# Input-load semaphores of a fused cross-attention and mixture-of-experts kernel, and removal of an unused Scalar-engine step semaphore

A Trainium2 kernel in raw Bass, reviewed for correctness before it was run.

## The reference

~~~python
import numpy as np
import jax
import jax.numpy as jnp
def _softmax(x, axis=-1):
    return jax.nn.softmax(x, axis=axis)
def _gelu(x):
    return jax.nn.gelu(x, approximate=True)
def _silu(x):
    return jax.nn.silu(x)
def _sigmoid(x):
    return jax.nn.sigmoid(x)
def _layernorm(x, axis=-1, eps=1e-05):
    m = jnp.mean(x, axis=axis, keepdims=True)
    v = jnp.var(x, axis=axis, keepdims=True)
    return (x - m) / jnp.sqrt(v + eps)
def _scatter_add(tgt, idx, src, axis=0):
    return tgt.at[idx].add(src)
def _segment_sum(src, seg, n):
    return jax.ops.segment_sum(src, seg, n)
kernel_name = 'mk_xattn_ffn_d1_seqx_r4_184825'
def setup_inputs(seed: int=0):
    np.random.seed(seed)
    _w = jnp.asarray
    def _rec_inputs():
        import jax
        import jax.numpy as jnp
        _rk = jax.random.key(seed)
        x = -0.000125 + 0.9999 * jax.random.normal(jax.random.fold_in(_rk, 1), (2, 512, 1024), jnp.float32)
        _lenS = 512 - jax.random.randint(jax.random.fold_in(_rk, 7), (2,), 0, max(1, 512 // 4) + 1, jnp.int32)
        _lenS2 = 1024 - jax.random.randint(jax.random.fold_in(_rk, 8), (2,), 0, max(1, 1024 // 4) + 1, jnp.int32)
        _ctx_4096P = jax.random.normal(jax.random.fold_in(_rk, 11), (2, 16, 1024), jnp.float32)
        _ctx_4096c = jax.random.dirichlet(jax.random.fold_in(_rk, 511), 0.3 * jnp.ones((16,), jnp.float32), (2, 1024))
        _ctx_4096t = jnp.einsum('bsk,bkd->bsd', _ctx_4096c, _ctx_4096P)
        _ctx_4096t = _ctx_4096t * jax.lax.rsqrt(jnp.mean(jnp.square(_ctx_4096t)) + 1e-12) * 0.953939
        ctx_4096 = -5.72187e-05 + 0.999849 * (_ctx_4096t + 0.3 * jax.random.normal(jax.random.fold_in(_rk, 611), (2, 1024, 1024), jnp.float32))
        return (x, ctx_4096)
    x, ctx_4096 = _rec_inputs()
    def _L0_xattn_setup():
        import jax, jax.numpy as jnp
        import numpy as np
        QMIN = 0.0
        QMAX = 255.0
        def fake_quant(x, scale, zp):
            s = scale.reshape(())
            z = zp.reshape(())
            q = jnp.clip(jnp.round(x / s + z), QMIN, QMAX)
            return (q - z) * s
        key = jax.random.key(seed)
        k1, k2 = jax.random.split(key)
        B, M, K, N = (4, 512, 1024, 1024)
        x1 = jax.random.normal(k1, (B, M, K), dtype=jnp.float32)
        x2 = jax.random.normal(k2, (B, K, N), dtype=jnp.float32)
        x1_scale = jnp.full((1,), 8.0 / 255.0, dtype=jnp.float32)
        x1_zp = jnp.full((1,), 128.0, dtype=jnp.float32)
        x2_scale = jnp.full((1,), 8.0 / 255.0, dtype=jnp.float32)
        x2_zp = jnp.full((1,), 128.0, dtype=jnp.float32)
        return {'x1': x1, 'x2': x2, 'x1_scale': x1_scale, 'x1_zp': x1_zp, 'x2_scale': x2_scale, 'x2_zp': x2_zp}
    _L0_xattn_all = _L0_xattn_setup()
    _L0_xattn_in = {k: v for k, v in _L0_xattn_all.items() if k in ('x1_scale', 'x1_zp', 'x2_scale', 'x2_zp')}
    del _L0_xattn_all
    def _L0_ffn_setup():
        import jax, jax.numpy as jnp
        import numpy as np
        B, S, D = (4, 512, 1024)
        NUM_EXPERTS, TOP_K = (3, 2)
        def _expert_outputs(h, w1, b1, w2, b2):
            pre = jnp.einsum('bsd,edf->ebsf', h, w1) + b1[:, None, None, :]
            act = jnp.stack([jnp.tanh(pre[0]), jax.nn.gelu(pre[1], approximate=False), jax.nn.silu(pre[2])])
            return jnp.einsum('ebsf,efd->ebsd', act, w2) + b2[:, None, None, :]
        key = jax.random.key(seed)
        ks = jax.random.split(key, 8)
        scale_in = 1.0 / np.sqrt(D)
        scale_gate = 1.0 / np.sqrt(D + 1)
        return {'h': jax.random.normal(ks[0], (B, S, D), dtype=jnp.float32), 'gate_w': jax.random.uniform(ks[1], (D + 1, NUM_EXPERTS), minval=-scale_gate, maxval=scale_gate, dtype=jnp.float32), 'gate_b': jnp.zeros((NUM_EXPERTS,), dtype=jnp.float32), 'w1': jax.random.uniform(ks[2], (NUM_EXPERTS, D, D), minval=-scale_in, maxval=scale_in, dtype=jnp.float32), 'b1': jnp.zeros((NUM_EXPERTS, D), dtype=jnp.float32), 'w2': jax.random.uniform(ks[3], (NUM_EXPERTS, D, D), minval=-scale_in, maxval=scale_in, dtype=jnp.float32), 'b2': jnp.zeros((NUM_EXPERTS, D), dtype=jnp.float32)}
    _L0_ffn_all = _L0_ffn_setup()
    _L0_ffn_in = {k: v for k, v in _L0_ffn_all.items() if k in ('gate_w', 'gate_b', 'w1', 'b1', 'w2', 'b2')}
    del _L0_ffn_all
    return {'x': x, 'ctx_4096': ctx_4096, 'L0_xattn_x1_scale': _L0_xattn_in['x1_scale'], 'L0_xattn_x1_zp': _L0_xattn_in['x1_zp'], 'L0_xattn_x2_scale': _L0_xattn_in['x2_scale'], 'L0_xattn_x2_zp': _L0_xattn_in['x2_zp'], 'L0_ffn_gate_w': _L0_ffn_in['gate_w'], 'L0_ffn_gate_b': _L0_ffn_in['gate_b'], 'L0_ffn_w1': _L0_ffn_in['w1'], 'L0_ffn_b1': _L0_ffn_in['b1'], 'L0_ffn_w2': _L0_ffn_in['w2'], 'L0_ffn_b2': _L0_ffn_in['b2']}
def reference(x, ctx_4096, L0_xattn_x1_scale, L0_xattn_x1_zp, L0_xattn_x2_scale, L0_xattn_x2_zp, L0_ffn_gate_w, L0_ffn_gate_b, L0_ffn_w1, L0_ffn_b1, L0_ffn_w2, L0_ffn_b2):
    import jax
    import jax.numpy as jnp
    def _L0_xattn_ref(x1, x2, x1_scale, x1_zp, x2_scale, x2_zp):
        import jax, jax.numpy as jnp
        import numpy as np
        QMIN = 0.0
        QMAX = 255.0
        def fake_quant(x, scale, zp):
            s = scale.reshape(())
            z = zp.reshape(())
            q = jnp.clip(jnp.round(x / s + z), QMIN, QMAX)
            return (q - z) * s
        q1 = fake_quant(x1, x1_scale, x1_zp)
        q2 = fake_quant(x2, x2_scale, x2_zp)
        return jnp.matmul(q1, q2)
    def _L0_ffn_ref(h, gate_w, gate_b, w1, b1, w2, b2):
        import jax, jax.numpy as jnp
        import numpy as np
        B, S, D = (4, 512, 1024)
        NUM_EXPERTS, TOP_K = (3, 2)
        def _expert_outputs(h, w1, b1, w2, b2):
            pre = jnp.einsum('bsd,edf->ebsf', h, w1) + b1[:, None, None, :]
            act = jnp.stack([jnp.tanh(pre[0]), jax.nn.gelu(pre[1], approximate=False), jax.nn.silu(pre[2])])
            return jnp.einsum('ebsf,efd->ebsd', act, w2) + b2[:, None, None, :]
        b, s, d = h.shape
        vision_len = int(s * 0.3)
        text_strength = jnp.mean(jnp.abs(h[:, vision_len:, :]), axis=(1, 2), keepdims=True)
        vision_strength = jnp.mean(jnp.abs(h[:, :vision_len, :]), axis=(1, 2), keepdims=True)
        modality_ratio = text_strength / (vision_strength + 1e-08)
        modality_ratio = jnp.broadcast_to(modality_ratio, (b, s, 1))
        router_input = jnp.concatenate([h, modality_ratio], axis=-1)
        gate_logits = router_input @ gate_w + gate_b
        gate_scores = jax.nn.softmax(gate_logits, axis=-1)
        top_val, top_idx = jax.lax.top_k(gate_scores, TOP_K)
        top_val = top_val / (jnp.sum(top_val, axis=-1, keepdims=True) + 1e-08)
        expert_out = _expert_outputs(h, w1, b1, w2, b2)
        moe_out = jnp.zeros_like(h)
        batch_idx = jnp.arange(b)
        for i in range(TOP_K):
            j = top_idx[:, 0, i]
            out_i = expert_out[j, batch_idx]
            moe_out = moe_out + top_val[..., i:i + 1] * out_i
        return moe_out
    x = x + _L0_xattn_ref(_layernorm(x, axis=-1), ctx_4096, L0_xattn_x1_scale, L0_xattn_x1_zp, L0_xattn_x2_scale, L0_xattn_x2_zp)
    x = x + _L0_ffn_ref(_layernorm(x, axis=-1), L0_ffn_gate_w, L0_ffn_gate_b, L0_ffn_w1, L0_ffn_b1, L0_ffn_w2, L0_ffn_b2)
    return x
_drawn_inputs = setup_inputs
def setup_inputs(seed=0):
    import zlib
    import numpy as np
    out = dict(_drawn_inputs(seed))
    spreads = {'L0_ffn_gate_b': (0.0, 0.8), 'L0_ffn_b1': (0.0, 0.8), 'L0_ffn_b2': (0.0, 2.0)}
    factors = {'L0_ffn_gate_w': 8.0, 'L0_ffn_w1': 8.0, 'L0_ffn_w2': 8.0}
    for name, (base, spread) in spreads.items():
        noise = np.random.default_rng([zlib.crc32(name.encode()), seed]).standard_normal(out[name].shape)
        drawn = base * np.exp(spread * noise) if base else spread * noise
        out[name] = jnp.asarray(drawn.astype(out[name].dtype))
    for name, factor in factors.items():
        out[name] = (out[name] * factor).astype(out[name].dtype)
    return out
~~~

## The kernel before

This version failed with a semaphore race:

~~~text
SemaphoreRace: DVE (I-1137) waits for semaphore $100 x_in0 >= 16, which can be met by SP (I-105) (incremented it to 16) and also by SP (I-109) (incremented it to 32): on hardware the wait may pass after either.
~~~

~~~python
from contextlib import ExitStack
import concourse.bass as bass
from concourse import mybir
B, S, D = 2, 512, 1024
KC = 1024
P = 128
NE = 3
TOP_K = 2
VISION = int(S * 0.3)
LN_EPS = 1e-5
QC = 128.0
TT = S // P
KT = D // P
H = D // 2
PAIRS = B * TOP_K
UNITS = 4
CH = 4
RAW = 8
CTXN = B * KT
ALU = mybir.AluOpType
ACT = mybir.ActivationFunctionType
AX = mybir.AxisListType
F32 = mybir.dt.float32
F32R = mybir.dt.float32r
BF16 = mybir.dt.bfloat16
U8 = mybir.dt.uint8
I32 = mybir.dt.int32
EXPERT_ACT = [ACT.Tanh, ACT.Gelu, ACT.Silu]
def build(nc, x, ctx_in, s1, z1, s2, z2, gate_w, gate_b, w1, b1, w2, b2, out):
    x_v = x.rearrange("b (t p) d -> (b t) p d", p=P)
    out_v = out.rearrange("b (t p) d -> (b t) p d", p=P)
    ctx_v = ctx_in.rearrange("b (k p) n -> (b k) p n", p=P)
    w1_v = w1.rearrange("e (k p) n -> p (e k) n", p=P)
    w2_v = w2.rearrange("e (k p) n -> p (e k) n", p=P)
    b1_v = b1.rearrange("e (f p) -> (e f) p", p=P)
    with ExitStack() as st:
        at = [(nc.sbuf_base + 63) // 64 * 64]
        def sb(name, shape, dt, offset=None):
            size = {F32: 4, F32R: 4, I32: 4, BF16: 2, U8: 1}[dt]
            for n in shape[1:]:
                size *= n
            here = at[0] if offset is None else offset
            if offset is None:
                at[0] += (size + 31) // 32 * 32
            return nc.alloc_sbuf_tensor_at(name, shape, dt, offset=here)
        def sem(name):
            return st.enter_context(nc.semaphore(name))
        w_hi, w_lo = [], []
        w_slot = []
        for i in range(2):
            w_slot.append(at[0])
            w_hi.append(sb(f"w_hi{i}", [P, KT, H], F32R))
            w_lo.append(sb(f"w_lo{i}", [P, KT, H], F32R))
        raw = sb("raw", [P, RAW, D], F32)
        xres = sb("xres", [P, B * TT, D], F32)
        hT_hi = sb("hT_hi", [P, KT, S], F32R)
        hT_lo = sb("hT_lo", [P, KT, S], F32R)
        act_at = at[0]
        act_hi = sb("act_hi", [P, KT, S], F32R)
        act_lo = sb("act_lo", [P, KT, S], F32R)
        hbuf = sb("hbuf", [P, 2, D], F32)
        b2row = hbuf[:, 0, :]
        scratch = sb("scratch", [P, 2, H], F32)
        ctxq = [sb(f"ctxq{b}", [P, KT, D], BF16, act_at + b * KT * D * 2) for b in range(B)]
        o = w_slot[1]
        q1T = sb("q1T", [P, KT, S], BF16, o); o += KT * S * 2
        q1 = sb("q1", [P, TT, D], BF16, o); o += TT * D * 2
        q1u = sb("q1u", [P, 2, D], U8, o); o += 2 * D
        ctxu = sb("ctxu", [P, 4, D], U8, o); o += 4 * D
        ybuf = sb("ybuf", [P, 2, D], F32, o); o += 2 * D * 4
        ident = sb("ident", [P, P], F32)
        ident_b = sb("ident_b", [P, P], BF16)
        ones = sb("ones", [P, P], F32)
        ones_b = sb("ones_b", [P, P], BF16)
        vis_text = sb("vis_text", [P, 2, TT], F32)
        gw = sb("gw", [P, KT, 4], F32)
        gw_hi = sb("gw_hi", [P, KT, 4], F32R)
        gw_lo = sb("gw_lo", [P, KT, 4], F32R)
        gw_last = sb("gw_last", [P, NE], F32)
        gb = sb("gb", [P, NE], F32)
        b1n = sb("b1n", [NE * KT, P], F32)
        b1T = sb("b1T", [P, NE * KT], F32)
        qp = sb("qp", [P, 4], F32)
        qc = sb("qc", [P, 8], F32)
        inv1, inv2, s12, d1, d2, c1, cd, kd = (qc[:, i:i + 1] for i in range(8))
        bn = sb("bn", [P, TT, 2, 6], F32)
        mv = sb("mv", [P, TT, 2], F32)
        var = sb("var", [P, TT], F32)
        std = sb("std", [P, TT], F32)
        rt = sb("rt", [P, 3, TT], F32)
        rstd = sb("rstd", [P, TT], F32)
        rowsum = sb("rowsum", [P, B * TT], F32)
        rterm = sb("rterm", [P, B * TT], F32)
        absum = sb("absum", [P, B * TT], F32)
        vt = sb("vt", [P, 2, TT], F32)
        vts = sb("vts", [P, 2], F32)
        ratio = sb("ratio", [P, 3], F32)
        gbias = sb("gbias", [P, NE], F32)
        lg = sb("lg", [P, NE, TT], F32)
        ex = sb("ex", [P, NE, TT], F32)
        sc = sb("sc", [P, NE, TT], F32)
        sel = sb("sel", [P, 8, TT], F32)
        pick = sb("pick", [1, 8], F32)
        expert = sb("expert", [1, PAIRS], I32)
        gate = sb("gate", [P, PAIRS * TT], F32)
        ps = st.enter_context(nc.psum_tensor("ps", [P, 8, 512], F32))
        x_in = [sem(f"x_in{t}") for t in range(TT)]
        raw_in = [sem(f"raw_in{i}") for i in range(RAW)]
        small_in = sem("small_in")
        b2_in = sem("b2_in")
        raw_done = sem("raw_done")
        const_ready = sem("const_ready")
        qc_ready = sem("qc_ready")
        gw_ready = sem("gw_ready")
        dve_step = sem("dve_step")
        act_step = sem("act_step")
        var_ready = sem("var_ready")
        std_ready = sem("std_ready")
        q1u_ready = sem("q1u_ready")
        q1_ready = sem("q1_ready")
        q1T_ps = sem("q1T_ps")
        q1T_ready = sem("q1T_ready")
        ctxq_ready = sem("ctxq_ready")
        attn_done = sem("attn_done")
        rterm_ready = sem("rterm_ready")
        col_ready = sem("col_ready")
        xcol_ready = sem("xcol_ready")
        y_ready = sem("y_ready")
        x1_ready = sem("x1_ready")
        h_ready = sem("h_ready")
        hT_ps = sem("hT_ps")
        hT_hi_ready = sem("hT_hi_ready")
        hT_lo_ready = sem("hT_lo_ready")
        abs_ready = sem("abs_ready")
        vt_ready = sem("vt_ready")
        ratio_ps = sem("ratio_ps")
        logit_ps = sem("logit_ps")
        exp_in = sem("exp_in")
        exp_ready = sem("exp_ready")
        sel_ready = sem("sel_ready")
        b1T_ps = sem("b1T_ps")
        b1T_ready = sem("b1T_ready")
        w_hi_ready = sem("w_hi_ready")
        g1_done = sem("g1_done")
        act_ready = sem("act_ready")
        act_lo_ready = sem("act_lo_ready")
        g2_done = sem("g2_done")
        y2_done = sem("y2_done")
        b2_used = sem("b2_used")
        out_done = sem("out_done")
        SMALL = 8
        def raw_chunk(n):
            return raw[:, n, :].rearrange("p (k n) -> p k n", k=2)
        block = st.enter_context(nc.Block())
        @block.sync
        def _(sp):
            for b in range(B):
                for t in range(TT):
                    sp.dma_start(xres[:, b * TT + t, :], x_v[b * TT + t]).then_inc(x_in[t], 16)
            for c in range(CTXN):
                if c >= RAW:
                    sp.wait_ge(raw_done, c - RAW + 1)
                sp.dma_start(raw[:, c % RAW, :], ctx_v[c]).then_inc(raw_in[c % RAW], 16)
            with sp.Fori(0, PAIRS) as p:
                sp.wait_ge(sel_ready, p + 1)
                e = sp.value_load(expert[0:1, bass.ds(p, 1)], min_val=0, max_val=NE - 1)
                for j in range(UNITS):
                    w_v = w1_v if j < 2 else w2_v
                    for g in range(CH):
                        n = CH * j + g
                        sp.wait_ge(raw_done, p * (UNITS * CH) + (CTXN + n - RAW + 1))
                        sp.dma_start(raw_chunk(n % RAW),
                                     w_v[:, bass.ds(e * KT + 2 * g, 2), (j % 2) * H:(j % 2 + 1) * H],
                                     ).then_inc(raw_in[n % RAW], 16)
                    if j == 0:
                        sp.wait_ge(b2_used, p * TT)
                        sp.dma_start(b2row, b2[bass.ds(e, 1), :].to_broadcast([P, D])).then_inc(b2_in, 16)
        @block.gpsimd
        def _(pool):
            nc.gpsimd.memset(ones[:], 1.0).then_inc(const_ready, 1)
            nc.gpsimd.memset(ones_b[:], 1.0).then_inc(const_ready, 1)
            nc.gpsimd.memset(gw[:], 0.0).then_inc(const_ready, 1)
            pool.wait_ge(const_ready, 3)
            nc.gpsimd.affine_select(out=ident[:], in_=ones[:], compare_op=ALU.is_equal, fill=0.0, base=0,
                                    pattern=[[-1, P]], channel_multiplier=1).then_inc(const_ready, 1)
            nc.gpsimd.affine_select(out=ident_b[:], in_=ones_b[:], compare_op=ALU.is_equal, fill=0.0, base=0,
                                    pattern=[[-1, P]], channel_multiplier=1).then_inc(const_ready, 1)
            nc.gpsimd.affine_select(out=vis_text[:, 0, :], in_=ones[:, 0:TT], compare_op=ALU.is_ge, fill=0.0,
                                    base=VISION - 1, pattern=[[-P, TT]], channel_multiplier=-1
                                    ).then_inc(const_ready, 1)
            nc.gpsimd.affine_select(out=vis_text[:, 1, :], in_=ones[:, 0:TT], compare_op=ALU.is_ge, fill=0.0,
                                    base=-VISION, pattern=[[P, TT]], channel_multiplier=1
                                    ).then_inc(const_ready, 1)
            for b in range(B):
                for k in range(KT):
                    c = b * KT + k
                    pool.wait_ge(raw_done, c + 1)
                    nc.gpsimd.tensor_scalar(ctxq[b][:, k, :], ctxu[:, c % 4, :], -QC, 1.0, ALU.add, ALU.mult
                                            ).then_inc(ctxq_ready, 1)
                for t in range(TT):
                    if t == 0:
                        pool.wait_ge(col_ready, 2 * b + 2)
                    pool.wait_ge(q1u_ready, b * TT + t + 1)
                    xt = xres[:, b * TT + t, :]
                    nc.gpsimd.tensor_tensor(xt, xt, scratch[:].rearrange("p a n -> p (a n)"), ALU.add
                                            ).then_inc(xcol_ready, 1)
            for b in range(B):
                for m in range(2 * TT):
                    pool.wait_ge(y2_done, (TOP_K * b + TOP_K - 1) * 2 * TT + m + 1)
                    t, c = b * TT + m % TT, (m // TT) * H
                    pool.dma_start(out_v[t, :, c:c + H], xres[:, t, c:c + H]).then_inc(out_done, 16)
            pool.wait_ge(out_done, 16 * B * 2 * TT)
        @block.scalar
        def _(act):
            with nc.allow_non_contiguous_dma(reason="small operands"):
                act.dma_start(qp[:, 0:1], s1.to_broadcast([P, 1])).then_inc(small_in, 16)
                act.dma_start(qp[:, 1:2], z1.to_broadcast([P, 1])).then_inc(small_in, 16)
                act.dma_start(qp[:, 2:3], s2.to_broadcast([P, 1])).then_inc(small_in, 16)
                act.dma_start(qp[:, 3:4], z2.to_broadcast([P, 1])).then_inc(small_in, 16)
                act.wait_ge(const_ready, 3)
                act.dma_start(gw[:, :, 0:NE], gate_w[0:D, :].rearrange("(k p) e -> p k e", p=P)
                              ).then_inc(small_in, 16)
                act.dma_start(gw_last[:], gate_w[D:D + 1, :].to_broadcast([P, NE])).then_inc(small_in, 16)
                act.dma_start(gb[:], gate_b.rearrange("(a e) -> a e", a=1).to_broadcast([P, NE])
                              ).then_inc(small_in, 16)
                act.dma_start(b1n[:], b1_v).then_inc(small_in, 16)
            def sqrt_var(i):
                act.wait_ge(var_ready, i)
                nc.scalar.activation(std[:], var[:], ACT.Sqrt).then_inc(std_ready, 1)
            def quant_ctx(c):
                act.wait_ge(raw_in[c % RAW], 16 * (c // RAW + 1))
                if c >= 4:
                    act.wait_ge(ctxq_ready, c - 3)
                nc.scalar.activation(ctxu[:, c % 4, :], raw[:, c % RAW, :], ACT.Identity,
                                     bias=qp[:, 3:4], scale=inv2).then_inc(raw_done, 1)
            def centre_q1(b, t):
                act.wait_ge(q1u_ready, b * TT + t + 1)
                if b:
                    act.wait_ge(q1T_ps, t + 1)
                nc.scalar.activation(q1[:, t, :], q1u[:, t % 2, :], ACT.Copy, bias=-QC,
                                     accum_out=rowsum[:, b * TT + t:b * TT + t + 1]).then_inc(q1_ready, 1)
            def load_q1T(b, t):
                act.wait_ge(q1T_ps, b * TT + t + 1)
                nc.scalar.activation(q1T[:, :, t * P:(t + 1) * P],
                                     ps[:, 6 + t % 2, :].bitcast(BF16).rearrange("p (k s) -> p k s", k=KT),
                                     ACT.Copy).then_inc(q1T_ready, 1)
            def col_term(b):
                act.wait_ge(attn_done, 5 * b + 3)
                if b:
                    act.wait_ge(xcol_ready, b * TT)
                    act.wait_ge(abs_ready, b * TT)
                    act.wait_ge(act_step, b * TT)
                for c in range(2):
                    nc.scalar.activation(scratch[:, c, :], ps[:, 4 + c, :], ACT.Copy, scale=c1
                                         ).then_inc(col_ready, 1)
            def attn_out(b, t):
                if t == 0:
                    act.wait_ge(rterm_ready, b + 1)
                act.wait_ge(attn_done, 5 * b + (t + 1 if t < 2 else t + 2))
                i = b * TT + t
                if i >= 2:
                    act.wait_ge(x1_ready, i - 1)
                for c in range(2):
                    nc.scalar.activation(ybuf[:, t % 2, c * H:(c + 1) * H], ps[:, 2 * (t % 2) + c, :],
                                         ACT.Identity, bias=rterm[:, i:i + 1], scale=s12).then_inc(y_ready, 1)
            def split_h(b, t):
                i = b * TT + t
                act.wait_ge(h_ready, i + 1)
                if i:
                    act.wait_ge(act_step, i)
                nc.scalar.activation(scratch[:].rearrange("p a n -> p (a n)"), hbuf[:, t % 2, :], ACT.Abs,
                                     accum_out=absum[:, i:i + 1]).then_inc(abs_ready, 1)
                act.wait_ge(hT_ps, i + 1)
                for c in range(2):
                    nc.scalar.activation(hT_hi[:, 4 * c:4 * c + 4, t * P:(t + 1) * P],
                                         ps[:, 4 + 2 * (t % 2) + c, :].rearrange("p (k s) -> p k s", k=4),
                                         ACT.Copy).then_inc(hT_hi_ready, 1)
            def gate_exp(b):
                act.wait_ge(exp_in, b + 1)
                nc.scalar.activation(ex[:], lg[:], ACT.Exp).then_inc(exp_ready, 1)
            act.wait_ge(qc_ready, 1)
            sqrt_var(1)
            quant_ctx(0)
            for t in range(TT):
                centre_q1(0, t)
                quant_ctx(t + 1)
                load_q1T(0, t)
            for k in range(TT + 1, KT):
                quant_ctx(k)
            sqrt_var(2)
            for t in range(TT):
                centre_q1(1, t)
            col_term(0)
            for t in range(TT):
                attn_out(0, t)
            for t in range(TT):
                load_q1T(1, t)
            sqrt_var(3)
            for t in range(TT):
                split_h(0, t)
                quant_ctx(KT + 2 * t)
                quant_ctx(KT + 2 * t + 1)
            gate_exp(0)
            def w_hi_chunk(n_of_p, p, n):
                u, g = n // CH, n % CH
                act.wait_ge(raw_in[n % RAW], p * (16 * UNITS * CH // RAW) + 16 * (CTXN // RAW + n // RAW + 1))
                if g == 0 and n_of_p is not None:
                    act.wait_ge(*n_of_p)
                nc.scalar.activation(w_hi[u % 2][:, 2 * g:2 * g + 2, :], raw_chunk(n % RAW), ACT.Copy
                                     ).then_inc(w_hi_ready, 1)
            for g in range(CH):
                w_hi_chunk(None, 0, g)
            col_term(1)
            for t in range(TT):
                attn_out(1, t)
            with act.Fori(0, B) as b:
                for s in range(TOP_K):
                    p = b * TOP_K + s
                    e = act.value_load(expert[0:1, bass.ds(p, 1)], min_val=0, max_val=NE - 1)
                    for ee in range(NE):
                        with act.If(e == ee):
                            for f in range(KT):
                                j, g = f // TT, f % TT
                                if j == 0:
                                    if s == 0:
                                        free = (g2_done, p * KT) if g == 0 else None
                                    else:
                                        free = (g2_done, p * KT)
                                else:
                                    free = (g1_done, p * KT + TT)
                                w_hi_chunk(free, p, CH * (j + 1) + g)
                                act.wait_ge(g1_done, p * KT + f + 1)
                                if f >= 2:
                                    act.wait_ge(act_lo_ready, p * KT + f - 1)
                                bias = b1T[:, ee * KT + f:ee * KT + f + 1]
                                nc.scalar.activation(scratch[:, f % 2, :], ps[:, f % 2, :], EXPERT_ACT[ee],
                                                     bias=bias)
                                nc.scalar.activation(act_hi[:, f, :], ps[:, f % 2, :], EXPERT_ACT[ee],
                                                     bias=bias).then_inc(act_ready, 1)
                    for g in range(CH):
                        w_hi_chunk((g1_done, p * KT + 2 * TT), p, CH * 3 + g)
                        if s == 1:
                            pass
                    if s == 0:
                        for g in range(CH):
                            w_hi_chunk((g2_done, p * KT + TT), p, CH * 4 + g)
                    else:
                        with act.If(b == 0):
                            sqrt_var(4)
                            for t in range(TT):
                                split_h(1, t)
                            gate_exp(1)
                            for g in range(CH):
                                w_hi_chunk((g2_done, 2 * KT - TT), 1, CH * 4 + g)
        @block.vector
        def _(dve):
            steps = [0]
            def then(ins):
                steps[0] += 1
                ins.then_inc(dve_step, 1)
                dve.wait_ge(dve_step, steps[0])
            V = nc.vector
            def tile_stats(b, t, src):
                for c in range(2):
                    last = V.bn_stats(bn[:, t, c, :], src[:, c * H:(c + 1) * H])
                then(last)
                then(V.bn_aggr(mv[:, t, :], bn[:, t].rearrange("p a s -> p (a s)")))
            def var_out():
                V.tensor_scalar(var[:], mv[:, :, 1], LN_EPS, None, ALU.add).then_inc(var_ready, 1)
            def rsqrt(i):
                dve.wait_ge(std_ready, i)
                then(V.reciprocal(rt[:, 0, :], std[:]))
                then(V.tensor_tensor(rt[:, 1, :], rt[:, 0, :], var[:], ALU.mult))
                then(V.tensor_tensor(rt[:, 2, :], rt[:, 1, :], rt[:, 0, :], ALU.mult))
                then(V.tensor_scalar(rt[:, 1, :], rt[:, 2, :], -0.5, 1.5, ALU.mult, ALU.add))
                then(V.tensor_tensor(rstd[:], rt[:, 1, :], rt[:, 0, :], ALU.mult))
            def norm(b, t, src):
                return V.tensor_scalar(hbuf[:, t % 2, :], src, mv[:, t, 0:1], rstd[:, t:t + 1],
                                       ALU.subtract, ALU.mult)
            def x_stats(b):
                for t in range(TT):
                    dve.wait_ge(x_in[t], 16 * (b + 1))
                    tile_stats(b, t, xres[:, b * TT + t, :])
                if b:
                    dve.wait_ge(std_ready, b)
                var_out()
            def q1_codes(b, t):
                i = b * TT + t
                then(norm(b, t, xres[:, i, :]))
                if i >= 2:
                    dve.wait_ge(q1_ready, i - 1)
                V.tensor_scalar(q1u[:, t % 2, :], hbuf[:, t % 2, :], inv1, qp[:, 1:2], ALU.mult, ALU.add
                                ).then_inc(q1u_ready, 1)
            def row_term(b):
                a = b * TT
                dve.wait_ge(q1_ready, a + TT)
                then(V.tensor_scalar(rterm[:, a:a + TT], rowsum[:, a:a + TT], d2, cd, ALU.mult, ALU.add))
                V.tensor_scalar(rterm[:, a:a + TT], rterm[:, a:a + TT], s12, None, ALU.mult
                                ).then_inc(rterm_ready, 1)
            def attn_add(b, t):
                i = b * TT + t
                dve.wait_ge(y_ready, 2 * i + 2)
                dve.wait_ge(xcol_ready, i + 1)
                V.tensor_tensor(xres[:, i, :], ybuf[:, t % 2, :], xres[:, i, :], ALU.add).then_inc(x1_ready, 1)
                dve.wait_ge(x1_ready, i + 1)
                tile_stats(b, t, xres[:, i, :])
            def h_tile(b, t):
                i = b * TT + t
                if t >= 2:
                    dve.wait_ge(hT_ps, i - 1)
                    dve.wait_ge(abs_ready, i - 1)
                norm(b, t, xres[:, i, :]).then_inc(h_ready, 1)
            def h_lo(b, t):
                i = b * TT + t
                for c in range(2):
                    dve.wait_ge(hT_hi_ready, 2 * i + c + 1)
                    V.tensor_tensor(hT_lo[:, 4 * c:4 * c + 4, t * P:(t + 1) * P],
                                    ps[:, 4 + 2 * (t % 2) + c, :].rearrange("p (k s) -> p k s", k=4),
                                    hT_hi[:, 4 * c:4 * c + 4, t * P:(t + 1) * P].bitcast(F32),
                                    ALU.subtract).then_inc(hT_lo_ready, 1)
            def choose(b):
                dve.wait_ge(abs_ready, (b + 1) * TT)
                ab = absum[:, b * TT:(b + 1) * TT]
                V.tensor_tensor(vt[:, 0, :], vis_text[:, 0, :], ab, ALU.mult).then_inc(vt_ready, 1)
                V.tensor_tensor(vt[:, 1, :], vis_text[:, 1, :], ab, ALU.mult).then_inc(vt_ready, 1)
                dve.wait_ge(ratio_ps, b + 1)
                then(V.tensor_reduce(vts[:], ps[:, 1, 0:2 * TT].rearrange("p (a t) -> p a t", a=2), AX.X, ALU.add))
                then(V.tensor_scalar(ratio[:, 0:1], vts[:, 0:1], 1.0 / (VISION * D), 1e-8, ALU.mult, ALU.add))
                then(V.reciprocal(ratio[:, 1:2], ratio[:, 0:1]))
                then(V.tensor_scalar(ratio[:, 2:3], vts[:, 1:2], 1.0 / ((S - VISION) * D), ratio[:, 1:2],
                                     ALU.mult, ALU.mult))
                then(V.scalar_tensor_tensor(out=gbias[:], in0=gw_last[:], scalar=ratio[:, 2:3], in1=gb[:],
                                            op0=ALU.mult, op1=ALU.add))
                dve.wait_ge(logit_ps, b + 1)
                lps = ps[:, 0, 0:4 * TT].rearrange("p (t e) -> p e t", e=4)
                for e in range(NE):
                    last = V.tensor_scalar(sc[:, e, :], lps[:, e, :], gbias[:, e:e + 1], None, ALU.add)
                then(last)
                top, low, mid, a, c = (sel[:, i, :] for i in range(5))
                then(V.tensor_tensor(a, sc[:, 0, :], sc[:, 1, :], ALU.max))
                then(V.tensor_tensor(top, a, sc[:, 2, :], ALU.max))
                for e in range(NE):
                    last = V.tensor_tensor(lg[:, e, :], sc[:, e, :], top, ALU.subtract)
                last.then_inc(exp_in, 1)
                dve.wait_ge(exp_ready, b + 1)
                then(V.tensor_tensor(a, ex[:, 0, :], ex[:, 1, :], ALU.add))
                then(V.tensor_tensor(c, a, ex[:, 2, :], ALU.add))
                then(V.reciprocal(a, c))
                for e in range(NE):
                    last = V.tensor_tensor(sc[:, e, :], ex[:, e, :], a, ALU.mult)
                then(last)
                V.tensor_tensor(a, sc[:, 0, :], sc[:, 1, :], ALU.max)
                then(V.tensor_tensor(c, sc[:, 0, :], sc[:, 1, :], ALU.min))
                V.tensor_tensor(top, a, sc[:, 2, :], ALU.max)
                V.tensor_tensor(low, c, sc[:, 2, :], ALU.min)
                then(V.tensor_tensor(a, a, sc[:, 2, :], ALU.min))
                then(V.tensor_tensor(mid, a, c, ALU.max))
                one = lambda i: pick[0:1, i:i + 1]
                s0 = lambda e: sc[0:1, e, 0:1]
                V.tensor_tensor(one(0), s0(0), top[0:1, 0:1], ALU.is_ge)
                V.tensor_tensor(one(1), s0(1), top[0:1, 0:1], ALU.is_ge)
                V.tensor_tensor(one(2), s0(1), low[0:1, 0:1], ALU.is_le)
                then(V.tensor_tensor(one(3), s0(2), low[0:1, 0:1], ALU.is_le))
                V.tensor_scalar(one(0), one(0), -1.0, 1.0, ALU.mult, ALU.add)
                V.tensor_scalar(one(1), one(1), -1.0, 2.0, ALU.mult, ALU.add)
                then(V.tensor_scalar(one(4), one(2), -1.0, 2.0, ALU.mult, ALU.add))
                then(V.tensor_tensor(one(5), one(0), one(1), ALU.mult))
                then(V.scalar_tensor_tensor(out=one(6), in0=one(4), scalar=one(3), in1=one(2),
                                            op0=ALU.mult, op1=ALU.add))
                then(V.tensor_tensor(one(7), one(5), one(6), ALU.add))
                V.tensor_copy(expert[0:1, 2 * b:2 * b + 1], one(5)).then_inc(sel_ready, 1)
                V.tensor_scalar(expert[0:1, 2 * b + 1:2 * b + 2], one(7), -1.0, 3.0, ALU.mult, ALU.add
                                ).then_inc(sel_ready, 1)
                then(V.tensor_tensor(a, top, mid, ALU.add))
                then(V.tensor_scalar(c, a, 1e-8, None, ALU.add))
                then(V.reciprocal(a, c))
                V.tensor_tensor(gate[:, 8 * b:8 * b + 4], top, a, ALU.mult)
                then(V.tensor_tensor(gate[:, 8 * b + 4:8 * b + 8], mid, a, ALU.mult))
            def w_lo_chunk(p, n):
                u, g = n // CH, n % CH
                dve.wait_ge(w_hi_ready, p * (UNITS * CH) + n + 1)
                V.tensor_tensor(w_lo[u % 2][:, 2 * g:2 * g + 2, :], raw_chunk(n % RAW),
                                w_hi[u % 2][:, 2 * g:2 * g + 2, :].bitcast(F32), ALU.subtract
                                ).then_inc(raw_done, 1)
            dve.wait_ge(small_in, 16 * SMALL)
            V.reciprocal(inv1, qp[:, 0:1])
            V.reciprocal(inv2, qp[:, 2:3])
            V.tensor_tensor(s12, qp[:, 0:1], qp[:, 2:3], ALU.mult)
            V.tensor_scalar(d1, qp[:, 1:2], -1.0, QC, ALU.mult, ALU.add)
            then(V.tensor_scalar(d2, qp[:, 3:4], -1.0, QC, ALU.mult, ALU.add))
            V.tensor_tensor(c1, s12, d1, ALU.mult)
            then(V.tensor_scalar(kd, d1, float(KC), None, ALU.mult))
            V.tensor_tensor(cd, kd, d2, ALU.mult).then_inc(qc_ready, 1)
            then(V.tensor_copy(gw_hi[:], gw[:]))
            V.tensor_tensor(gw_lo[:], gw[:], gw_hi[:].bitcast(F32), ALU.subtract).then_inc(gw_ready, 1)
            dve.wait_ge(b1T_ps, 1)
            V.tensor_copy(b1T[:], ps[:, 0, 0:NE * KT]).then_inc(b1T_ready, 1)
            for b in range(B):
                x_stats(b)
                rsqrt(b + 1)
                for t in range(TT):
                    q1_codes(b, t)
            row_term(0)
            row_term(1)
            for t in range(TT):
                attn_add(0, t)
            var_out()
            rsqrt(3)
            h_tile(0, 0)
            for t in range(TT):
                if t + 1 < TT:
                    h_tile(0, t + 1)
                h_lo(0, t)
            choose(0)
            for g in range(CH):
                w_lo_chunk(0, g)
            for t in range(TT):
                attn_add(1, t)
            var_out()
            with dve.Fori(0, B) as b:
                for s in range(TOP_K):
                    p = b * TOP_K + s
                    dve.wait_ge(b2_in, p * 16 + 16)
                    for f in range(KT):
                        w_lo_chunk(p, CH * (f // TT + 1) + f % TT)
                        if f < TT:
                            if f == 0:
                                dve.wait_ge(y2_done, p * KT)
                            xt = xres[:, bass.ds(b * TT + f, 1), :].rearrange("p a n -> p (a n)")
                            V.scalar_tensor_tensor(out=xt, in0=b2row, scalar=gate[:, bass.ds(p * TT + f, 1)],
                                                   in1=xt, op0=ALU.mult, op1=ALU.add).then_inc(b2_used, 1)
                        dve.wait_ge(act_ready, p * KT + f + 1)
                        V.tensor_tensor(act_lo[:, f, :], scratch[:, f % 2, :], act_hi[:, f, :].bitcast(F32),
                                        ALU.subtract).then_inc(act_lo_ready, 1)
                    dve.wait_ge(b2_used, p * TT + TT)
                    def result(m):
                        dve.wait_ge(g2_done, p * KT + m + 1)
                        c = (m // TT) * H
                        xt = xres[:, bass.ds(b * TT + m % TT, 1), c:c + H].rearrange("p a n -> p (a n)")
                        V.scalar_tensor_tensor(out=xt, in0=ps[:, 2 + m % 2, :],
                                               scalar=gate[:, bass.ds(p * TT + m % TT, 1)],
                                               in1=xt, op0=ALU.mult, op1=ALU.add).then_inc(y2_done, 1)
                    for g in range(CH):
                        w_lo_chunk(p, CH * 3 + g)
                    if s == 0:
                        for m in range(TT):
                            result(m)
                        for g in range(CH):
                            w_lo_chunk(p, CH * 4 + g)
                            result(TT + g)
                    else:
                        with dve.If(b == 0):
                            rsqrt(4)
                            h_tile(1, 0)
                        for m in range(TT):
                            with dve.If(b == 0):
                                if m + 1 < TT:
                                    h_tile(1, m + 1)
                                h_lo(1, m)
                            result(m)
                        with dve.If(b == 0):
                            choose(1)
                        for g in range(CH):
                            with dve.If(b == 0):
                                w_lo_chunk(1, CH * 4 + g)
                            result(TT + g)
        @block.tensor
        def _(pe):
            T = nc.tensor
            def transpose_q1(b, t):
                i = b * TT + t
                pe.wait_ge(q1_ready, i + 1)
                if i >= 2:
                    pe.wait_ge(q1T_ready, i - 1)
                bank = ps[:, 6 + t % 2, :].bitcast(BF16)
                for k in range(KT):
                    last = T.transpose(bank[:, k * P:(k + 1) * P], q1[:, t, k * P:(k + 1) * P], ident_b[:])
                last.then_inc(q1T_ps, 1)
            def attention(b):
                pe.wait_ge(q1T_ready, b * TT + TT)
                for k in range(KT):
                    pe.wait_ge(ctxq_ready, b * KT + k + 1)
                    for t in range(2):
                        for c in range(2):
                            last = T.matmul(ps[:, 2 * t + c, :], q1T[:, k, t * P:(t + 1) * P],
                                            ctxq[b][:, k, c * H:(c + 1) * H], start=k == 0, stop=k == KT - 1)
                        if k == KT - 1:
                            last.then_inc(attn_done, 1)
                    for c in range(2):
                        last = T.matmul(ps[:, 4 + c, :], ones_b[:], ctxq[b][:, k, c * H:(c + 1) * H],
                                        start=k == 0, stop=k == KT - 1)
                last.then_inc(attn_done, 1)
                for t in range(2, TT):
                    pe.wait_ge(y_ready, 2 * (b * TT + t - 1))
                    for k in range(KT):
                        for c in range(2):
                            last = T.matmul(ps[:, 2 * (t % 2) + c, :], q1T[:, k, t * P:(t + 1) * P],
                                            ctxq[b][:, k, c * H:(c + 1) * H], start=k == 0, stop=k == KT - 1)
                    last.then_inc(attn_done, 1)
            def transpose_h(b, t):
                i = b * TT + t
                pe.wait_ge(h_ready, i + 1)
                if t >= 2:
                    pe.wait_ge(hT_lo_ready, 2 * (i - 1))
                for k in range(KT):
                    last = T.transpose(ps[:, 4 + 2 * (t % 2) + k // 4, (k % 4) * P:(k % 4 + 1) * P],
                                       hbuf[:, t % 2, k * P:(k + 1) * P], ident[:])
                last.then_inc(hT_ps, 1)
            def gate_products(b):
                pe.wait_ge(vt_ready, 2 * b + 2)
                T.matmul(ps[:, 1, 0:2 * TT], ones[:], vt[:].rearrange("p a t -> p (a t)"), start=True, stop=True
                         ).then_inc(ratio_ps, 1)
                for t in range(TT):
                    pe.wait_ge(hT_lo_ready, 2 * (b * TT + t) + 2)
                    n = 0
                    for k in range(KT):
                        tok = slice(t * P, (t + 1) * P)
                        for h, g in ((hT_hi, gw_hi), (hT_hi, gw_lo), (hT_lo, gw_hi)):
                            last = T.matmul(ps[:, 0, 4 * t:4 * t + 4], h[:, k, tok], g[:, k, :],
                                            start=n == 0, stop=n == 3 * KT - 1)
                            n += 1
                last.then_inc(logit_ps, 1)
            pe.wait_ge(const_ready, 7)
            pe.wait_ge(small_in, 16 * SMALL)
            T.transpose(ps[:, 0, 0:NE * KT], b1n[:], ident[0:NE * KT, 0:NE * KT]).then_inc(b1T_ps, 1)
            pe.wait_ge(b1T_ready, 1)
            for t in range(TT):
                transpose_q1(0, t)
            attention(0)
            for t in range(TT):
                transpose_q1(1, t)
            pe.wait_ge(col_ready, 2)
            pe.wait_ge(q1T_ready, 2 * TT)
            for t in range(TT):
                transpose_h(0, t)
            pe.wait_ge(y_ready, 2 * TT)
            pe.wait_ge(gw_ready, 1)
            gate_products(0)
            pe.wait_ge(hT_lo_ready, 2 * TT)
            pe.wait_ge(exp_in, 1)
            attention(1)
            pe.wait_ge(y_ready, 4 * TT)
            with pe.Fori(0, B) as b:
                for s in range(TOP_K):
                    p = b * TOP_K + s
                    for f in range(KT):
                        j, g = f // TT, f % TT
                        if f >= 2:
                            pe.wait_ge(act_ready, p * KT + f - 1)
                        n = 0
                        fs = slice(g * P, (g + 1) * P)
                        for k in range(KT):
                            if g == 0 and k % 2 == 0:
                                pe.wait_ge(raw_done, p * (UNITS * CH) + (CTXN + CH * j + k // 2 + 1))
                            for w, h in ((w_hi, hT_hi), (w_hi, hT_lo), (w_lo, hT_hi)):
                                last = T.matmul(ps[:, f % 2, :], w[j][:, k, fs], h[:, k, :],
                                                start=n == 0, stop=n == 3 * KT - 1)
                                n += 1
                        last.then_inc(g1_done, 1)
                    for m in range(2 * TT):
                        j, t = m // TT, m % TT
                        if m >= 2:
                            pe.wait_ge(y2_done, p * KT + m - 1)
                        n = 0
                        tok = slice(t * P, (t + 1) * P)
                        for k in range(KT):
                            if t == 0 and k % 2 == 0:
                                pe.wait_ge(raw_done, p * (UNITS * CH) + (CTXN + CH * (2 + j) + k // 2 + 1))
                            if m == 0:
                                pe.wait_ge(act_lo_ready, p * KT + k + 1)
                            for a, w in ((act_hi, w_hi), (act_hi, w_lo), (act_lo, w_hi)):
                                last = T.matmul(ps[:, 2 + m % 2, :], a[:, k, tok], w[j][:, k, :],
                                                start=n == 0, stop=n == 3 * KT - 1)
                                n += 1
                        last.then_inc(g2_done, 1)
                        if s == 1 and m < TT:
                            with pe.If(b == 0):
                                transpose_h(1, m)
                        if s == 1 and m == TT:
                            with pe.If(b == 0):
                                gate_products(1)
_INS = ["x", "ctx_4096", "L0_xattn_x1_scale", "L0_xattn_x1_zp", "L0_xattn_x2_scale", "L0_xattn_x2_zp",
        "L0_ffn_gate_w", "L0_ffn_gate_b", "L0_ffn_w1", "L0_ffn_b1", "L0_ffn_w2", "L0_ffn_b2"]
def kernel(**inputs):
    import numpy as np
    import concourse.bacc as bacc
    from concourse.bass_utils import run_bass_kernel_spmd
    nc = bacc.Bacc("TRN2", target_bir_lowering=False, num_devices=1)
    arrays, args = {}, []
    for name in _INS:
        a = np.ascontiguousarray(inputs[name])
        arrays[f"in_{name}_dram"] = a
        args.append(nc.dram_tensor(f"in_{name}_dram", a.shape, mybir.dt.from_np(a.dtype), kind="ExternalInput").ap())
    out = nc.dram_tensor("out_0_dram", (B, S, D), F32, kind="ExternalOutput").ap()
    build(nc, *args, out)
    r = run_bass_kernel_spmd(nc, [arrays], core_ids=[0])
    return r.results[0]["out_0_dram"]
~~~

## The change

Each of the eight x tiles now gets its own load semaphore, so the Vector engine's wait for a tile can be met only by that tile's DMA. The `act_step` semaphore and its waits are dropped: nothing increments it, and the Scalar engine's own order plus the existing cross-engine semaphores are meant to cover the `scratch` buffer. An empty branch in the expert loop is also removed. The rest of the hand-synchronised pipeline stays as it was: quantised attention, layernorm, routing, and expert GEMMs with hi/lo float32r splits.

~~~diff
--- before.py
+++ after.py
@@ -103,18 +103,17 @@
         pick = sb("pick", [1, 8], F32)
         expert = sb("expert", [1, PAIRS], I32)
         gate = sb("gate", [P, PAIRS * TT], F32)
         ps = st.enter_context(nc.psum_tensor("ps", [P, 8, 512], F32))
-        x_in = [sem(f"x_in{t}") for t in range(TT)]
+        x_in = [sem(f"x_in{i}") for i in range(B * TT)]
         raw_in = [sem(f"raw_in{i}") for i in range(RAW)]
         small_in = sem("small_in")
         b2_in = sem("b2_in")
         raw_done = sem("raw_done")
         const_ready = sem("const_ready")
         qc_ready = sem("qc_ready")
         gw_ready = sem("gw_ready")
         dve_step = sem("dve_step")
-        act_step = sem("act_step")
         var_ready = sem("var_ready")
         std_ready = sem("std_ready")
         q1u_ready = sem("q1u_ready")
         q1_ready = sem("q1_ready")
@@ -155,9 +154,9 @@
         @block.sync
         def _(sp):
             for b in range(B):
                 for t in range(TT):
-                    sp.dma_start(xres[:, b * TT + t, :], x_v[b * TT + t]).then_inc(x_in[t], 16)
+                    sp.dma_start(xres[:, b * TT + t, :], x_v[b * TT + t]).then_inc(x_in[b * TT + t], 16)
             for c in range(CTXN):
                 if c >= RAW:
                     sp.wait_ge(raw_done, c - RAW + 1)
                 sp.dma_start(raw[:, c % RAW, :], ctx_v[c]).then_inc(raw_in[c % RAW], 16)
@@ -248,9 +247,8 @@
                 act.wait_ge(attn_done, 5 * b + 3)
                 if b:
                     act.wait_ge(xcol_ready, b * TT)
                     act.wait_ge(abs_ready, b * TT)
-                    act.wait_ge(act_step, b * TT)
                 for c in range(2):
                     nc.scalar.activation(scratch[:, c, :], ps[:, 4 + c, :], ACT.Copy, scale=c1
                                          ).then_inc(col_ready, 1)
             def attn_out(b, t):
@@ -265,10 +263,8 @@
                                          ACT.Identity, bias=rterm[:, i:i + 1], scale=s12).then_inc(y_ready, 1)
             def split_h(b, t):
                 i = b * TT + t
                 act.wait_ge(h_ready, i + 1)
-                if i:
-                    act.wait_ge(act_step, i)
                 nc.scalar.activation(scratch[:].rearrange("p a n -> p (a n)"), hbuf[:, t % 2, :], ACT.Abs,
                                      accum_out=absum[:, i:i + 1]).then_inc(abs_ready, 1)
                 act.wait_ge(hT_ps, i + 1)
                 for c in range(2):
@@ -338,10 +334,8 @@
                                 nc.scalar.activation(act_hi[:, f, :], ps[:, f % 2, :], EXPERT_ACT[ee],
                                                      bias=bias).then_inc(act_ready, 1)
                     for g in range(CH):
                         w_hi_chunk((g1_done, p * KT + 2 * TT), p, CH * 3 + g)
-                        if s == 1:
-                            pass
                     if s == 0:
                         for g in range(CH):
                             w_hi_chunk((g2_done, p * KT + TT), p, CH * 4 + g)
                     else:
@@ -378,9 +372,9 @@
                 return V.tensor_scalar(hbuf[:, t % 2, :], src, mv[:, t, 0:1], rstd[:, t:t + 1],
                                        ALU.subtract, ALU.mult)
             def x_stats(b):
                 for t in range(TT):
-                    dve.wait_ge(x_in[t], 16 * (b + 1))
+                    dve.wait_ge(x_in[b * TT + t], 16)
                     tile_stats(b, t, xres[:, b * TT + t, :])
                 if b:
                     dve.wait_ge(std_ready, b)
                 var_out()
~~~

## The check

The check is the build for the chip, then a run in the instruction-level simulator with its race detector on. The run must end, and the outputs must be finite and agree with the reference within bounds. The ways it can end:

A. it passes
B. a data race: two accesses to the same memory (SBUF, PSUM or DRAM) that nothing orders, a PSUM bank conflict among them
C. a semaphore race: a wait that different increments can meet, or an increment or clear that is not ordered with a wait and can change what the wait sees
D. deadlock or hang: instructions wait on each other for ever, whether the build finds the cycle, the simulator stops, or the run times out
E. NaN or inf turns up in an output or on the way
F. wrong values: finite, but they differ from the reference by more than the check allows
G. a read of memory that was never written or still holds another tile's data, or an access out of bounds
H. the build refuses the kernel: no space, an operand or instruction that the hardware rules do not allow, or a check of the builder such as low-precision accumulation
I. the chip stops the program with an error

## The review, before the run

**The change itself.** `x_in[b * TT + t]` receives one DMA and is waited on once at 16, so the reported race is gone. `act_step` had waits and no increments, so its waits (`act_step >= 1` in `split_h(0,1)`) would have hung. Removing them ends that hang. What must then be checked is every use of `scratch`.

**Checked and found safe**
- `raw_in`: a slot's next DMA waits on `raw_done`, which follows the Scalar engine's wait on the previous load. At p=0, n=0 the wait is 48 after two ctx loads.
- `small_in` (128) and `out_done` (256) wait for the full sum of their DMAs.
- `raw_done` has two producers, ACT for 1..16 and DVE afterwards. They are ordered through `w_hi_ready`.
- `expert`: ACT has no `sel_ready` wait. Its `raw_in` wait on the same pair's weights follows SP's `sel_ready` wait.
- `hbuf`/`b2row`: the p=0 load follows `sel_ready`, itself after `abs_ready` and `logit_ps`. The p=2 load needs `sel_ready >= 3`, after batch 1's h tiles.
- Aliases: q1T and q1 lie in `w_hi1`, overwritten only after `attn_done >= 10`. ybuf, ctxu and q1u lie in `w_lo1`, written by DVE after `xcol_ready >= 8`. ctxq lies under act_hi/act_lo, written after attention(1).
- PSUM: banks 4–7 are guarded by `col_ready`, `q1T_ready` and `hT_lo_ready`; banks 0–3 by `y_ready`, `act_ready` and `y2_done`. The routing reads of banks 0/1 finish before p=2, because PE waits `raw_done >= 49`.
- The s=1, b=0 interleave of `transpose_h(1,m)`, `split_h`, `h_lo` and `result` makes progress. `dve_step` is used in the loop only inside `If(b == 0)`, so its static counts hold.
- Routing arithmetic, the zero-point terms and the second-expert index `3 - (top + low)` match the reference.

**`scratch`, use by use**
- `col_term(0)` writes it and Pool reads it in four adds. `split_h(0,0)` overwrites it after `h_ready >= 1`. That follows `attn_add(0,3)`, which waited `xcol_ready >= 4`. Ordered.
- `col_term(1)` waits `xcol_ready >= 4` and `abs_ready >= 4`. Ordered.
- Pool then reads all of `scratch` for i=4..7 with `nc.gpsimd.tensor_tensor(xt, xt, scratch[:]...)`.
- The next writer is the expert loop, p=0, f=0 and f=1: `nc.scalar.activation(scratch[:, f % 2, :], ps[:, f % 2, :], EXPERT_ACT[ee], ...)`. This place deserves the least trust.

What ACT has learned of Pool by f=0:
- The last `attn_out(1,3)` waits `x1_ready >= 6`. This proves adds i=0..5 are done and says nothing of i=6 or i=7.
- `w_hi_chunk` for n=4 waits `raw_in[4] >= 48`. That DMA needed only `raw_done >= 13` and `sel_ready >= 1`. Its `g2_done >= 0` wait is trivial.
- `g1_done >= 1` comes from PE, which waited `y_ready >= 16` (ACT's own) and `raw_done` 17..20. Those four increments come from `w_lo_chunk(0, g)`, which DVE issues before `attn_add(1, t)`.
- `act_lo_ready` is waited on only for `f >= 2`.

DVE's waits `xcol_ready >= 7` and `>= 8` therefore reach ACT only at f=2. Pool's reads for i=6 and i=7 and ACT's writes at f=0 and f=1 touch the same SBUF bytes with no chain between them. The Trainium skill's overview page says engines run in parallel and are ordered only by semaphores. Simulated timing probably keeps the accesses apart, because the first GEMM is long, but an ordering-based detector does not count that as order. `act.wait_ge(xcol_ready, B * TT)` before the loop would close it.

Batch 1's `Abs` writes and later pairs' f=0 are ordered, through `h_ready` and `g2_done >= p*KT`.

**Remaining doubt.** The detector could credit the PE wait with increments past 20, which would hide the race. uint8 rounding and float32r accuracy cannot be confirmed by reading.

Chances: A 15%, B 66%, C 5%, D 4%, E 1%, F 5%, G 1%, H 2%, I 1%.

Forecast: B

## The result

The version failed with a data race.

~~~text
RaceCondition: Single-core race (core 0)
WRITE(scratch_60) without proper synchronization with prior op WRITE(scratch_60) which is Activation instruction #46, but this WRITE is only synchronized with Activation instructions through #45.
Prior Instruction I-458 : ACT Activation wait:S[h_ready]>=1 out=[dt.float32@scratch_60_set:[[1024, 128], [1, 1024]], dt.float32@absum_90_set:[[8, 128], [1, 1]]] in=[dt.float32@hbuf_59_set:[[2048, 128], [1, 1024]], 0, 1, 0] func=ActivationFunctionType.Abs  update:S[abs_ready]++1
Current Instruction I-469 : ACT Activation wait:S[h_ready]>=2 out=[dt.float32@scratch_60_set:[[1024, 128], [1, 1024]], dt.float32@absum_90_set+1:[[8, 128], [1, 1]]] in=[dt.float32@hbuf_59_set+1024:[[2048, 128], [1, 1024]], 0, 1, 0] func=ActivationFunctionType.Abs  update:S[abs_ready]++1
~~~

## The repair

A later version passed the same check. Against the failing version:

~~~diff
--- before.py
+++ after.py
@@ -264,6 +264,8 @@
             def split_h(b, t):
                 i = b * TT + t
                 act.wait_ge(h_ready, i + 1)
+                if i:
+                    act.wait_ge(abs_ready, i)
                 nc.scalar.activation(scratch[:].rearrange("p a n -> p (a n)"), hbuf[:, t % 2, :], ACT.Abs,
                                      accum_out=absum[:, i:i + 1]).then_inc(abs_ready, 1)
                 act.wait_ge(hT_ps, i + 1)
@@ -309,6 +311,7 @@
             col_term(1)
             for t in range(TT):
                 attn_out(1, t)
+            act.wait_ge(xcol_ready, B * TT)
             with act.Fori(0, B) as b:
                 for s in range(TOP_K):
                     p = b * TOP_K + s
~~~

## Which parts matter

Each of these was run through the same check:

- only the part of the repair at lines 267 to 267 (from `nc.scalar.activation(scratch[:].rearrange("p a n -> p (a n)"), hbuf[:,`) of the failing version: failed with a data race ("RaceCondition: Single-core race (core 0) / WRITE(scratch_60) without proper synchronization with prior op READ(scratch_60) which is Pool instruction #36, but this WRITE is only synchronized with Pool instructions through #34. / Prior Instruction I-331 :  PL TensorTensor wait:S[q1u_ready]>=8 out=[dt.float32@xres_54_set+7168:[[8192, 128], [1, 1024]]] in=[dt.float32@xres_54_set+7168:[[8192, 128], [1, 1024]], dt.float32@scratch_60_set:[[1024, 128], [1, 1024]]] op=AluOpType.add  update:S[xcol_ready]++1")
- only the part of the repair at lines 312 to 312 (from `with act.Fori(0, B) as b:`) of the failing version: failed with a data race, as before

## Why

**The reported race.** `split_h` throws its full-width result into one shared buffer: `nc.scalar.activation(scratch[:].rearrange("p a n -> p (a n)"), hbuf[:, t % 2, :], ACT.Abs, ...)`. Every call writes all of `scratch`. The change removed `act.wait_ge(act_step, i)` in front of that write and put nothing in its place.

The two instructions can be placed from the message. I-458 waits `h_ready>=1` and writes `absum` column 0, so it is `split_h(0, 0)`. I-469 waits `h_ready>=2` and writes column 1, so it is `split_h(0, 1)`. Both are writes by ACT.

The checker does not accept ACT's program order as completion. It asks which ACT instructions are proven finished when I-469 starts, and finds the ones through #45, one short of the Abs at #46.

**Why the waits in between prove nothing about #46:**
- `h_ready >= 2` comes from `h_tile(0, 1)`. DVE issues it before `h_lo(0, 0)`, so before any wait on `hT_hi_ready`. Its wait on `abs_ready` applies only for `t >= 2`.
- Before it, DVE ran `rsqrt(3)`, which waits for `std_ready` from `sqrt_var(3)`. That Sqrt is the last activation ACT issues before the Abs, which agrees with "through #45".
- `hT_ps >= 1` comes from PE, whose transposes for tile 0 read `hbuf` and `ident` and wait for no ACT instruction at or after the Abs.
- `quant_ctx(8)` and `quant_ctx(9)` wait on `raw_in` and `ctxq_ready`. Those go back to ACT instructions before the Abs.

The gap recurs. `h_tile(0, 2)` waits `abs_ready >= 1`, which proves tile 0 but not tile 1. By the same reading, tile 3 and batch 1's t = 1 to 3 also lack proof of the Abs just before (not run separately).

**A second race behind it.** Pool's adds read `scratch` for i = 4 to 7, and the expert loop writes `scratch[:, f % 2, :]`. At f = 0 and f = 1 ACT has last learned of Pool through `x1_ready >= 6`, which covers i = 0 to 5.

The run with only the `split_h` part reports this kind of race. The prior READ is a Pool add with `q1u_ready>=8` and `xres` offset 7168 = 7 × 1024, so i = 7. ACT is synchronised through #34 while this add is #36, which fits a last proven add of i = 5. The current instruction is not printed in that run. It must come at or after the start of the loop, because a wait placed just before the loop removes the report.

**The repair.**
- `act.wait_ge(abs_ready, i)` under `if i:` makes ACT wait for the Abs of tile i-1. The counter rises once per `split_h`, so the threshold is exact.
- `act.wait_ge(xcol_ready, B * TT)` waits for all eight Pool adds before the expert loop.

Both are real waits on the producer's completion, so they create the missing order. The part runs show that both are needed: the first alone exposes the Pool race, and the second alone fails with a data race as before.

**Unrelated lines.** The per-tile `x_in` semaphores answer the earlier report, which does not come back. Dropping the empty `if s == 1: pass` has no effect. Removing the `act_step` waits was itself right, since nothing in the listing increments that semaphore. By reading, the old version would have stopped there (not run that far). What was missing was a replacement in `split_h`.

The evidence does not settle which expert-loop trip the second report names.

## On a chip

The reported Abs-over-Abs race does no visible harm by the code: nothing reads `scratch` between the two writes, and each call's `accum_out` goes to its own `absum` column. The Pool race could corrupt `xres` if Pool were late, since the Trainium skill's "Trainium Architecture — The Big Picture" says engines run in parallel and synchronise only through semaphores. Nothing shown measures either on a chip.

## The review in hindsight

The letter was right, and the race that the review named is real. The run with only the `split_h` part reports Pool's i = 7 read of `scratch`, synchronised two Pool instructions short. The review also wrote the second half of the repair, `act.wait_ge(xcol_ready, B * TT)`, word for word.

It missed the race that fired first. It said that "What must then be checked is every use of `scratch`", but its list goes from `split_h(0,0)` straight to `col_term(1)`. It never compares one `split_h` with the next, although the diff had just removed a wait at exactly that point.

The later line "Batch 1's `Abs` writes and later pairs' f=0 are ordered, through `h_ready` and `g2_done >= p*KT`" would, for t = 1 to 3, need `h_ready` to follow the preceding Abs; against Pool and the expert loop it holds. In `h_tile` the wait `dve.wait_ge(abs_ready, i - 1)` stands under `if t >= 2:` and proves the Abs two tiles back, not the one just before. Reading that line beside the removed `act.wait_ge(act_step, i)` would have shown the gap. Other code pointed the same way: the Vector engine's `then()` helper waits on its own semaphore after an instruction.

## What to carry to other kernels

When a wait is deleted because its semaphore is never incremented, ask which hazard it was meant to cover and find another completion signal for that hazard. Check writes by one engine to one throw-away buffer against each other too: the race detector here did not take program order on ACT as completion. Where a wait names an earlier index, as `abs_ready >= i - 1` does, count exactly which trip it proves. After one race is closed, look for the next on the same buffer, since the detector reported one at a time here.
